# A change to a kernel

A Trainium2 kernel in raw Bass. Each change is traced through the code before it is run; then its result is given, and at the end why.

## The inputs

From the reference program:

~~~python
kernel_name = 'mk_seq_preln_d1_jaxref_r8_72a439'
_drawn_inputs = setup_inputs
def setup_inputs(seed: int=0):
    np.random.seed(seed)
    _w = jnp.asarray
    def _L0_attn_setup():
        import jax, jax.numpy as jnp
        import numpy as np
        B, N, D = (4, 512, 128)
        H, F = (16, 128)
        HD = D // H
        key = jax.random.key(seed)
        k1, k2, k3, k4, k5 = jax.random.split(key, 5)
        x = jax.random.normal(k1, (B, N, D), dtype=jnp.float32)
        W_qkv = jax.random.normal(k2, (3 * D, D), dtype=jnp.float32) * np.sqrt(2.0 / D)
        proj = jax.random.normal(k3, (H, HD, F), dtype=jnp.float32) / np.sqrt(HD)
        W_out = jax.random.normal(k4, (D, D), dtype=jnp.float32) * np.sqrt(2.0 / D)
        b_out = jnp.zeros((D,), dtype=jnp.float32)
        return {'x': x, 'W_qkv': W_qkv, 'proj': proj, 'W_out': W_out, 'b_out': b_out}
    _L0_attn_in = _L0_attn_setup()
    def _L0_ffn_setup():
        import jax, jax.numpy as jnp
        import numpy as np
        EMBED_DIM = 128
        HIDDEN_DIM = 512
        NUM_EXPERTS = 8
        TOP_K = 2
        key = jax.random.key(seed)
        ks = jax.random.split(key, 4)
        std1 = float(np.sqrt(2.0 / EMBED_DIM))
        std2 = float(np.sqrt(2.0 / HIDDEN_DIM))
        x = jax.random.normal(ks[0], (1, 256, EMBED_DIM), dtype=jnp.float32)
        w_router = jax.random.normal(ks[1], (EMBED_DIM, NUM_EXPERTS), dtype=jnp.float32) * 0.02
        w1 = jax.random.normal(ks[2], (NUM_EXPERTS, EMBED_DIM, HIDDEN_DIM), dtype=jnp.float32) * std1
        b1 = jnp.zeros((NUM_EXPERTS, HIDDEN_DIM), dtype=jnp.float32)
        w2 = jax.random.normal(ks[3], (NUM_EXPERTS, HIDDEN_DIM, EMBED_DIM), dtype=jnp.float32) * std2
        b2 = jnp.zeros((NUM_EXPERTS, EMBED_DIM), dtype=jnp.float32)
        return {'x': x, 'w_router': w_router, 'w1': w1, 'b1': b1, 'w2': w2, 'b2': b2}
    _L0_ffn_in = _L0_ffn_setup()
    _d = {'L0_attn_x': _L0_attn_in['x'], 'L0_attn_W_qkv': _L0_attn_in['W_qkv'], 'L0_attn_proj': _L0_attn_in['proj'], 'L0_attn_W_out': _L0_attn_in['W_out'], 'L0_attn_b_out': _L0_attn_in['b_out'], 'L0_ffn_w_router': _L0_ffn_in['w_router'], 'L0_ffn_w1': _L0_ffn_in['w1'], 'L0_ffn_b1': _L0_ffn_in['b1'], 'L0_ffn_w2': _L0_ffn_in['w2'], 'L0_ffn_b2': _L0_ffn_in['b2']}
    _x0 = _d['L0_attn_x']
    _d['L0_attn_x'] = jax.random.normal(jax.random.fold_in(jax.random.key(seed), 1), (8, 256, 128), dtype=_x0.dtype)
    del _x0
    return _d
def setup_inputs(seed=0):
    import zlib
    import numpy as np
    out = dict(_drawn_inputs(seed))
    spreads = {'L0_attn_b_out': (0.0, 0.1), 'L0_ffn_b1': (0.0, 0.377), 'L0_ffn_b2': (0.0, 0.378)}
    factors = {}
    for name, (base, spread) in spreads.items():
        noise = np.random.default_rng([zlib.crc32(name.encode()), seed]).standard_normal(out[name].shape)
        drawn = base * np.exp(spread * noise) if base else spread * noise
        out[name] = jnp.asarray(drawn.astype(out[name].dtype))
    for name, factor in factors.items():
        out[name] = (out[name] * factor).astype(out[name].dtype)
    return out
~~~

## The kernel

This version passes the check below. Parts that the changes do not touch are left out, as marked.

~~~python
import math
from contextlib import ExitStack
import concourse.bass as bass
from concourse import mybir
F32 = mybir.dt.float32
F32R = mybir.dt.float32r
U32 = mybir.dt.uint32
ALU = mybir.AluOpType
ACT = mybir.ActivationFunctionType
AX = mybir.AxisListType
P = 128
D = 128
B, N = 8, 256
T = B * N // P
TPB = N // P
H, HD, F = 16, 8, 128
G = 4
HG = H // G
KS = 97
U = 16
RING = 4
FR = 8
SLOT = 16
CH = 4
TC = T // CH
E, HID = 8, 512
C = HID // P
GT = 512
TG = GT // P
NG = T * P // GT
EPS = 1e-5
LAG = 3
UE = E * C
WARM_UP = 3
CONSTS = 6
def build(nc, x, wqkvT, proj3, woT, bout, wr, wcat, b1, b2, ident, expert_no, gates_dram, out):
    with ExitStack() as ctx:
        def sb(name, shape, dt=F32):
            return ctx.enter_context(nc.sbuf_tensor(name, shape, dt))
        def ps(name, shape):
            return ctx.enter_context(nc.psum_tensor(name, shape, F32))
        def sem(name):
            return ctx.enter_context(nc.semaphore(name))
        ident_s = sb("ident_s", [P, P])
        wqkvT_s = sb("wqkvT_s", [D, 3 * D])
        woT_s = sb("woT_s", [D, D])
        bout_s = sb("bout_s", [P, D])
        proj_st = sb("proj_st", [KS, H * F], F32R)
        wr_s = sb("wr_s", [D, E])
        w_raw = sb("w_raw", [P, 2, 2, HID])
        w_hi = sb("w_hi", [P, 2, E, HID], F32R)
        w_lo = sb("w_lo", [P, 2, E, HID], F32R)
        b1_s = sb("b1_s", [P, E, C])
        b2_s = sb("b2_s", [D, E])
        expert_no_s = sb("expert_no_s", [P, E])
        half_neg = sb("half_neg", [P, TC])
        euler = sb("euler", [P, (TG) * E])
        warm = sb("warm", [P, 1])
        x_all = sb("x_all", [P, T, D])
        stats = sb("stats", [P, T, 6])
        mv = sb("mv", [P, T, 2])
        rstd = sb("rstd", [P, T])
        qk_hi = sb("qk_hi", [D, 2, T * P], F32R)
        qk_lo = sb("qk_lo", [D, 2, T * P], F32R)
        v_all = sb("v_all", [P, T, D])
        v_z = sb("v_z", [P, 2, TPB, H, 2 * SLOT])
        stack = sb("stack", [KS, 2, G, 2, N], F32R)
        exps = sb("exps", [P, RING, 512])
        feats = sb("feats", [P, FR, 512])
        xn = feats[:, 0:2, :].rearrange("p k (j d) -> p k j d", d=D)
        proj_raw = feats[0:KS, 4:8, :].rearrange("p a n -> p (a n)")
        xnT = exps[:, 0:2, :]
        kvT = sb("kvT", [P, 2 * F])
        kv_z = sb("kv_z", [F, H, 2 * SLOT])
        atT = sb("atT", [P, 2 * N])
        rden = sb("rden", [P, TPB * H])
        attn = sb("attn", [P, TPB, D])
        attnT = sb("attnT", [D, N])
        stats2 = sb("stats2", [P, TPB, 6])
        mv2 = sb("mv2", [P, TPB, 2])
        rstd2 = sb("rstd2", [P, TPB])
        x1_cur = sb("x1_cur", [P, 2, TPB, D])
        xn2 = sb("xn2", [P, TPB, D])
        xn2T = v_all[:].rearrange("p t d -> p (t d)")
        lmax = sb("lmax", [P, T])
        lexp = sb("lexp", [P, T, E])
        lsum = sb("lsum", [P, T])
        probs = sb("probs", [P, T, E])
        top8 = sb("top8", [P, T, 8])
        topi = sb("topi", [P, T, 8], U32)
        topf = sb("topf", [P, T, 2])
        chosen = sb("chosen", [P, 2, T, E])
        gate = sb("gate", [P, T, E])
        gate_T = sb("gate_T", [E, 2, GT])
        res = sb("res", [P, TG, D])
        gel = feats[:, 0:4, :]
        acc = feats[:, 4, :]
        gated = feats[:, 6:8, :]
        gate_w = exps[:, 0:2, :]
        gel_hi = qk_hi[:, 0, :].rearrange("p (a n) -> p a n", n=GT)
        gel_lo = qk_lo[:, 0, :].rearrange("p (a n) -> p a n", n=GT)
        x_hi = qk_hi[:, 1, :].rearrange("p (g n) -> p g n", n=GT)
        x_lo = qk_lo[:, 1, :].rearrange("p (g n) -> p g n", n=GT)
        feat_ps = ps("feat_ps", [P, RING, 512])
        kv_ps = ps("kv_ps", [P, 512])
        at_ps = ps("at_ps", [P, 512])
        mix_ps = ps("mix_ps", [P, 512])
        x_ps = ps("x_ps", [P, 512])
        consts_in = sem("consts_in")
        first_in = sem("first_in")
        ones_in = sem("ones_in")
        projw_in = sem("projw_in")
        gate_in = [sem("gate_in_even"), sem("gate_in_odd")]
        w_in = [sem("w_in_even"), sem("w_in_odd")]
        x_in = [sem("x_in_0"), sem("x_in_1"), sem("x_in_rest")]
        pool_set = sem("pool_set")
        zeros_set = sem("zeros_set")
        proj_split = sem("proj_split")
        ln_stats = sem("ln_stats")
        ln_mv = sem("ln_mv")
        ln_veps = sem("ln_veps")
        ln_rstd = sem("ln_rstd")
        ln_xn = sem("ln_xn")
        xb_done = sem("xb_done")
        xnT_ps = sem("xnT_ps")
        xnT_sb = sem("xnT_sb")
        qk_mm = sem("qk_mm")
        v_mm = sem("v_mm")
        hi_done = sem("hi_done")
        lo_done = sem("lo_done")
        v_done = sem("v_done")
        feat_mm = sem("feat_mm")
        exp_done = sem("exp_done")
        feat_done = sem("feat_done")
        feat_used = sem("feat_used")
        vz_done = sem("vz_done")
        kvT_sb = sem("kvT_sb")
        kvz_ps = sem("kvz_ps")
        kvz_sb = sem("kvz_sb")
        atT_sb = sem("atT_sb")
        atok_ps = sem("atok_ps")
        den_done = sem("den_done")
        rden_done = sem("rden_done")
        attn_done = sem("attn_done")
        attnT_ps = sem("attnT_ps")
        attnT_sb = sem("attnT_sb")
        y_mm = sem("y_mm")
        x1_done = sem("x1_done")
        x1_kept = sem("x1_kept")
        l2_stats = sem("l2_stats")
        l2_mv = sem("l2_mv")
        l2_veps = sem("l2_veps")
        l2_rstd = sem("l2_rstd")
        l2_xn = sem("l2_xn")
        xn2T_ps = sem("xn2T_ps")
        xn2T_sb = sem("xn2T_sb")
        logit_mm = sem("logit_mm")
        route = sem("route")
        lexp_done = sem("lexp_done")
        whi_done = sem("whi_done")
# ... lines 161 to 165 left out
        gateT_ps = sem("gateT_ps")
        gateT_sb = sem("gateT_sb")
        gate_out = sem("gate_out")
        hid_mm = sem("hid_mm")
        gelu_done = sem("gelu_done")
        ghi_act = sem("ghi_act")
        ghi_dve = sem("ghi_dve")
        glo_done = sem("glo_done")
        down_mm = sem("down_mm")
        gated_done = sem("gated_done")
        acc_done = sem("acc_done")
        back_ps = sem("back_ps")
        res_done = sem("res_done")
        stored = sem("stored")
        dve_met = sem("dve_met")
        pool_met = sem("pool_met")
        sp_met = sem("sp_met")
        stack_in = [sem("stack_in_even"), sem("stack_in_odd")]
        stack_first = [sem(f"stack_first_{g}") for g in range(G)]
        logits_at = ((0, T - TG, kv_ps), (T - TG, T, at_ps))
        def is_first(b):
            return isinstance(b, int) and b == 0
        def batches(eng, body):
            body(0, 0, 0, True, False, False)
            body(1, 1, 0, True, True, False)
            with eng.Fori(0, B // 2 - 1) as i:
                body(i * 2 + 2, 0, i + 1, True, True, True)
                body(i * 2 + 3, 1, i + 1, True, True, True)
        GATES_AT = {2: 0, 18: 1, 22: 2, 28: 3}
        def xnT_bank(c):
            return x_ps if c % 2 == 0 else kv_ps
        def gate_bank(q):
            return kv_ps if q == 0 else at_ps
        def groups(eng, body):
            body(0, True, False)
            body(1, True, True)
            with eng.Fori(2, NG) as g:
                body(g, True, True)
            body(NG, False, True)
        x1_v = x_all[:].rearrange("p (b j) d -> p b (j d)", j=TPB)
        xn2T_v = xn2T.rearrange("p (b n) -> p b n", n=N)
        block = ctx.enter_context(nc.Block())
        @block.sync
        def _(sp):
            xt = x.rearrange("(t p) d -> p t d", p=P)
            sp.dma_start(x_all[:, 0:TC, :], xt[:, 0:TC, :]).then_inc(x_in[0], 16)
            sp.dma_start(ident_s[:], ident).then_inc(first_in, 16)
            sp.dma_start(wqkvT_s[:], wqkvT).then_inc(first_in, 16)
            sp.dma_start(x_all[:, TC:2 * TC, :], xt[:, TC:2 * TC, :]).then_inc(x_in[1], 16)
            sp.dma_start(proj_raw, proj3).then_inc(projw_in, 16)
            sp.dma_start(x_all[:, 2 * TC:T, :], xt[:, 2 * TC:T, :]).then_inc(x_in[2], 16)
            for k in range(2):
                sp.dma_start(w_raw[:, k, :, :], wcat[k]).then_inc(w_in[k], 16)
            hi_v = qk_hi[:].bitcast(F32).rearrange("p s (b n) -> p s b n", n=N)
            lo_v = qk_lo[:].bitcast(F32).rearrange("p s (b n) -> p s b n", n=N)
            st = stack[:].bitcast(F32)
            def stack_batch(b, k, hi_rows, lo_rows):
                for g in range(G):
                    there = stack_first[g] if is_first(b) else stack_in[k]
                    rows = slice(32 * g, 32 * g + 32)
                    for at, src in ((0, hi_rows), (32, lo_rows), (64, hi_rows)):
                        sp.dma_start(st[at:at + 32, k, g, :, :], src[rows]).then_inc(there, 16)
            sp.dma_start(woT_s[:], woT).then_inc(consts_in, 16)
            sp.dma_start(bout_s[:], bout).then_inc(consts_in, 16)
            sp.dma_start(wr_s[:], wr).then_inc(consts_in, 16)
            sp.dma_start(expert_no_s[:], expert_no).then_inc(consts_in, 16)
            sp.dma_start(b1_s[:], b1).then_inc(consts_in, 16)
            sp.dma_start(b2_s[:], b2).then_inc(consts_in, 16)
            sp.wait_ge(proj_split, 1)
            for k in range(2):
                sp.dma_start(st[96:97, k].rearrange("p g s n -> p (g s n)"),
                             proj_st[96:97, :].bitcast(F32)).then_inc(ones_in, 16)
            sp.wait_ge(hi_done, 1)
            sp.wait_ge(lo_done, 1)
            for b in range(2):
                stack_batch(b, b, hi_v[:, :, b, :], lo_v[:, :, b, :])
            wcat_v = wcat.rearrange("(i k) p w n -> i k p w n", k=2)
            hi_k = qk_hi[:].bitcast(F32).rearrange("p s (i k n) -> p s i k n", n=N, k=2)
            lo_k = qk_lo[:].bitcast(F32).rearrange("p s (i k n) -> p s i k n", n=N, k=2)
            with sp.Fori(1, B // 2) as i:
                for k in range(2):
                    sp.wait_ge(feat_mm, i * (2 * U) + (k - 1) * U)
                    sp.sem_inc(sp_met)
                    sp.wait_ge(hi_done, i + 1)
                    sp.sem_inc(sp_met)
                    sp.wait_ge(lo_done, i + 1)
                    sp.sem_inc(sp_met)
                    stack_batch(i, k, hi_k[:, :, i, k, :], lo_k[:, :, i, k, :])
                    sp.wait_ge(wlo_done, i * 2 + (k - 1))
                    sp.sem_inc(sp_met)
                    sp.dma_start(w_raw[:, k, :, :], wcat_v[i, k]).then_inc(w_in[k], 16)
            ot = out.rearrange("(g t p) d -> g p t d", p=P, t=TG)
            gates_v = gates_dram.rearrange("e (g n) -> e g n", n=GT)
            def gates_out(g):
                sp.wait_ge(gateT_sb, g + 1)
                if g:
                    sp.wait_ge(gate_out, 16 * g)
                sp.dma_start(gates_v[:, g, :], gate_T[:, g % 2, :]).then_inc(gate_out, 16)
            def body(g, units, tail):
                if is_first(g):
                    gates_out(0)
                if units:
                    sp.wait_ge(gate_out, g * 16 + 16)
                    sp.sem_inc(sp_met)
                for e in range(E if units else 4):
                    if units:
                        if not (isinstance(g, int) and g == 0 and e < 2):
                            sp.wait_ge(gated_done, g * E + (e - 1))
                            sp.sem_inc(sp_met)
                        sp.dma_start(gate_w[:, e % 2, :], gates_v[e:e + 1, g, :].to_broadcast((P, GT))
                                     ).then_inc(gate_in[e % 2], 16)
                    if is_first(g) and e >= 5:
                        gates_out(e - 4)
                    if tail and e == 3:
                        sp.wait_ge(res_done, g)
                        sp.sem_inc(sp_met)
                        sp.dma_start(ot[g - 1], res[:]).then_inc(stored, 16)
            groups(sp, body)
            sp.wait_ge(stored, 16 * NG)
        @block.gpsimd
        def _(pool):
            pool.memset(half_neg[:], -0.5).then_inc(pool_set, 1)
            pool.memset(euler[:], math.e).then_inc(pool_set, 1)
            for c in range(CH):
                ts = slice(c * TC, (c + 1) * TC)
                pool.wait_ge(ln_mv, TC * (c + 1))
                pool.tensor_scalar(rstd[:, ts], mv[:, ts, 1], EPS, None, ALU.add).then_inc(ln_veps, 1)
                pool.wait_ge(ln_veps, c + 1)
                pool.wait_ge(pool_set, 1)
                pool.tensor_tensor(rstd[:, ts], rstd[:, ts], half_neg[:], ALU.pow).then_inc(ln_rstd, 1)
            pool.memset(v_z[:], 0.0).then_inc(pool_set, 1)
            pool.memset(kv_z[:], 0.0).then_inc(pool_set, 1)
            pool.wait_ge(pool_set, 3)
            ones_at = v_z[:].rearrange("p k j (s l h) c -> p l (k j s) h c", s=2, l=2)
            for l in range(2):
                pool.memset(ones_at[:, l, :, :, SLOT * l + HD], 1.0).then_inc(pool_set, 1)
            v_src = v_all[:].rearrange("p (b j) (s l h d) -> p b l (j s) h d", j=TPB, s=2, l=2, h=HG)
            def body(b, k, r, units, tail, norm):
                if units:
                    pool.wait_ge(v_done, r + 1)
                    pool.sem_inc(pool_met)
                    if not (isinstance(b, int) and b < 2):
                        pool.wait_ge(feat_used, b * U - (2 * U - 8))
                        pool.sem_inc(pool_met)
                    for l in range(2):
                        dst = v_z[:, k, :, :, :].rearrange("p j (s l h) c -> p l (j s) h c", s=2, l=2)
                        pool.tensor_copy(dst[:, l, :, :, SLOT * l:SLOT * l + HD], v_src[:, b, l]).then_inc(vz_done, 1)
                if norm:
                    pool.wait_ge(x1_done, b - 1)
                    pool.sem_inc(pool_met)
                    pool.wait_ge(l2_mv, b * 2 - 2)
                    pool.sem_inc(pool_met)
                    pool.tensor_scalar(rstd2[:], mv2[:, :, 1], EPS, None, ALU.add).then_inc(l2_veps, 1)
                    pool.wait_ge(l2_veps, b - 1)
                    pool.tensor_tensor(rstd2[:], rstd2[:], half_neg[:, 0:TPB], ALU.pow).then_inc(l2_rstd, 1)
                    pool.wait_ge(l2_rstd, b - 1)
                    pool.sem_inc(pool_met)
                    for j in range(TPB):
                        pool.tensor_scalar(xn2[:, j, :], x1_cur[:, k, j, :], mv2[:, j, 0:1], rstd2[:, j:j + 1],
                                           ALU.subtract, ALU.mult).then_inc(l2_xn, 1)
                    pool.tensor_copy(x1_v[:, b - 2, :], x1_cur[:, k].rearrange("p j d -> p (j d)")).then_inc(x1_kept, 1)
                if is_first(b):
                    pool.wait_ge(consts_in, 16 * CONSTS)
                    pool.wait_ge(ln_xn, T)
                    pool.tensor_tensor(x_all[:], x_all[:],
                                       bout_s[:].rearrange("p (o d) -> p o d", o=1).to_broadcast((P, T, D)),
                                       ALU.add).then_inc(xb_done, 1)
                if units:
                    pool.wait_ge(whi_done, b * 2 + 2)
                    pool.tensor_tensor(w_lo[:, :, b, :], w_raw[:, k, :, :], w_hi[:, :, b, :].bitcast(F32),
                                       ALU.subtract).then_inc(wlo_done, 1)
            batches(pool, body)
            def x_lo_of(g):
                pool.wait_ge(xhi_done, g + 1)
                pool.tensor_tensor(x_lo[:, g, :], xn2T[:, g * GT:(g + 1) * GT], x_hi[:, g, :].bitcast(F32),
                                   ALU.subtract).then_inc(xlo_done, 1)
            x_lo_of(0)
            body(B, 0, B // 2, False, True, True)
            body(B + 1, 1, B // 2, False, False, True)
            x_lo_of(1)
# ... lines 346 to 364 left out
        def _(dve):
            def stats_of(c):
                for t in range(c * TC, (c + 1) * TC):
                    dve.bn_stats(stats[:, t, :], x_all[:, t, :]).then_inc(ln_stats, 1)
                dve.wait_ge(ln_stats, (c + 1) * TC)
                for t in range(c * TC, (c + 1) * TC):
                    dve.bn_aggr(mv[:, t, :], stats[:, t, :]).then_inc(ln_mv, 1)
            def norm_of(c):
                dve.wait_ge(ln_rstd, c + 1)
                if c >= 2:
                    dve.wait_ge(xnT_ps, c - 1)
                for j in range(TC):
                    t = c * TC + j
                    dve.tensor_scalar(xn[:, c % 2, j, :], x_all[:, t, :], mv[:, t, 0:1], rstd[:, t:t + 1],
                                      ALU.subtract, ALU.mult).then_inc(ln_xn, 1)
            def lo_of(c):
                dve.wait_ge(hi_done, c + 1)
                cs = slice(c * TC * P, (c + 1) * TC * P)
                dve.tensor_tensor(qk_lo[:, :, cs], feat_ps[:, 2 * (c % 2):2 * (c % 2) + 2, :],
                                  qk_hi[:, :, cs].bitcast(F32), ALU.subtract).then_inc(lo_done, 1)
            dve.memset(atT[:], 0.0).then_inc(zeros_set, 1)
            dve.wait_ge(x_in[0], 16)
            stats_of(0)
            dve.wait_ge(x_in[1], 16)
            stats_of(1)
            norm_of(0)
            dve.wait_ge(x_in[2], 16)
            stats_of(2)
            norm_of(1)
# ... lines 394 to 397 left out
            lo_of(1)
            dve.wait_ge(proj_split, 1)
            dve.tensor_tensor(proj_st[64:96, :], proj_raw[64:96, :], proj_st[64:96, :].bitcast(F32),
                              ALU.subtract).then_inc(proj_split, 1)
            lo_of(2)
            lo_of(3)
            by_head = mix_ps[:].rearrange("p (t c) -> p t c", c=SLOT)
            def l2_stats_of(b, k):
                dve.wait_ge(x1_done, b + 1)
                dve.sem_inc(dve_met)
                for j in range(TPB):
                    dve.bn_stats(stats2[:, j, :], x1_cur[:, k, j, :]).then_inc(l2_stats, 1)
            def l2_mv_of(b):
                dve.wait_ge(l2_stats, b * 2 + 2)
                dve.sem_inc(dve_met)
                for j in range(TPB):
                    dve.bn_aggr(mv2[:, j, :], stats2[:, j, :]).then_inc(l2_mv, 1)
            def den_of(b):
                dve.wait_ge(atok_ps, b + 1)
                dve.tensor_scalar(rden[:], by_head[:, :, HD], 1e-8, None, ALU.add).then_inc(den_done, 1)
            def rden_of(b):
                dve.wait_ge(den_done, b + 1)
                dve.reciprocal(rden[:], rden[:]).then_inc(rden_done, 1)
            def attn_of(b):
                dve.wait_ge(rden_done, b + 1)
                dve.tensor_tensor(attn[:].rearrange("p j (h d) -> p (j h) d", d=HD), by_head[:, :, 0:HD],
                                  rden[:].rearrange("p (t o) -> p t o", o=1).to_broadcast((P, TPB * H, HD)),
                                  ALU.mult).then_inc(attn_done, 1)
            def x1_of(b, k):
                dve.wait_ge(y_mm, b + 1)
                dve.tensor_tensor(x1_cur[:, k].rearrange("p j d -> p (j d)"), mix_ps[:, 0:TPB * D], x1_v[:, b, :],
                                  ALU.add).then_inc(x1_done, 1)
            def body(b, k, r, units, tail, norm):
                for u in range(U):
                    dve.wait_ge(exp_done, b * U + (u + 1))
                    if not (isinstance(b, int) and b * U + u < FR):
                        dve.wait_ge(feat_used, b * U + (u + 1 - FR))
                    dve.scalar_tensor_tensor(out=feats[:, u % FR, :], in0=exps[:, u % RING, :], scalar=1.0,
                                             in1=feat_ps[:, u % RING, :], op0=ALU.min, op1=ALU.max
                                             ).then_inc(feat_done, 1)
# ... lines 438 to 455 left out
            def link(ins):
                nonlocal step
                step += 1
                ins.then_inc(route, 1)
                dve.wait_ge(route, step)
            def over_experts(t, n):
                return t.rearrange("p (t o) -> p t o", o=1).to_broadcast((P, n, E))
            def shifted_of(r):
                t0, t1, bank = logits_at[r]
                lg = bank[:, 0:(t1 - t0) * E].rearrange("p (t e) -> p t e", e=E)
                dve.wait_ge(logit_mm, t1)
                link(dve.tensor_reduce(lmax[:, t0:t1], lg, AX.X, ALU.max))
                dve.tensor_tensor(lexp[:, t0:t1, :], lg, over_experts(lmax[:, t0:t1], t1 - t0),
                                  ALU.subtract).then_inc(shifted, 1)
            def probs_of(r):
                t0, t1, _ = logits_at[r]
                dve.wait_ge(lexp_done, r + 1)
                link(dve.tensor_reduce(lsum[:, t0:t1], lexp[:, t0:t1, :], AX.X, ALU.add))
                link(dve.reciprocal(lsum[:, t0:t1], lsum[:, t0:t1]))
                link(dve.tensor_tensor(probs[:, t0:t1, :], lexp[:, t0:t1, :],
                                       over_experts(lsum[:, t0:t1], t1 - t0), ALU.mult))
            def largest_of(t0, t1):
                for t in range(t0, t1):
                    ins = dve.max(top8[:, t, :], probs[:, t, :])
                link(ins)
                for t in range(t0, t1):
                    ins = dve.max_index(topi[:, t, :], top8[:, t, :], probs[:, t, :])
                link(ins)
                link(dve.tensor_copy(topf[:, t0:t1, :], topi[:, t0:t1, 0:2]))
            def gates_of(t0, t1):
                en = expert_no_s[:].rearrange("p (o e) -> p o e", o=1).to_broadcast((P, t1 - t0, E))
                for c in range(2):
                    link(dve.tensor_tensor(chosen[:, c, t0:t1, :], en,
                                           topf[:, t0:t1, c:c + 1].to_broadcast((P, t1 - t0, E)), ALU.is_equal))
                link(dve.tensor_tensor(chosen[:, 0, t0:t1, :], chosen[:, 0, t0:t1, :], chosen[:, 1, t0:t1, :],
                                       ALU.add))
                dve.tensor_tensor(gate[:, t0:t1, :], probs[:, t0:t1, :], chosen[:, 0, t0:t1, :],
                                  ALU.mult).then_inc(gates_done, 1)
# ... lines 494 to 499 left out
            attn_of(B - 1)
            x1_g = x_all[:].rearrange("p (g t) d -> p g (t d)", t=TG)
            def body(g, units, tail):
                for u in range(UE):
# ... lines 504 to 524 left out
                        if not (isinstance(g, int) and g == 0 and u < 4):
                            dve.wait_ge(down_mm, g * UE + (u - 3))
                        dve.tensor_copy(gel_hi[:, c, :], gel[:, c, :]).then_inc(ghi_dve, 1)
                        dve.wait_ge(ghi_act, g * (UE // 2) + (u // 2 + 1))
                        dve.tensor_tensor(gel_lo[:, c - 1, :], gel[:, c - 1, :], gel_hi[:, c - 1, :].bitcast(F32),
                                          ALU.subtract).then_inc(glo_done, 1)
                        dve.wait_ge(ghi_dve, g * (UE // 2) + (u // 2 + 1))
                        dve.tensor_tensor(gel_lo[:, c, :], gel[:, c, :], gel_hi[:, c, :].bitcast(F32),
                                          ALU.subtract).then_inc(glo_done, 1)
                    if u % C == 3 and (units or u == 3) and not (u == 3 and not tail):
                        q = (u - 7) // C
                        ee, n = q % E, g * E + q
                        dve.wait_ge(down_mm, g * UE + (C * q + C))
                        dve.wait_ge(gate_in[ee % 2], g * (16 * E // 2) + 16 * (q // 2 + 1))
                        if ee == 0:
                            if tail:
                                dve.wait_ge(back_ps, g)
                        elif not (isinstance(g, int) and g == 0 and ee < 3):
                            dve.wait_ge(acc_done, g * 7 + {1: 0, 2: -1, 7: -2}.get(ee, ee - 2))
                        dve.scalar_tensor_tensor(out=acc if ee == 0 else gated[:, ee % 2, :],
                                                 in0=(x_ps, mix_ps)[ee % 2][:], scalar=b2_s[:, ee:ee + 1],
                                                 in1=gate_w[:, ee % 2, :], op0=ALU.add, op1=ALU.mult
                                                 ).then_inc(gated_done, 1)
                    if tail and u == 9:
                        dve.wait_ge(back_ps, g)
                        if isinstance(g, int) and g == 1:
                            dve.wait_ge(x1_kept, B)
                        else:
                            dve.wait_ge(stored, g * 16 - 16)
                        dve.tensor_tensor(res[:].rearrange("p t d -> p (t d)"), kv_ps[:], x1_g[:, g - 1, :],
                                          ALU.add).then_inc(res_done, 1)
            groups(dve, body)
        @block.scalar
        def _(act):
            def xnT_of(c):
                act.wait_ge(xnT_ps, c + 1)
                if c >= 2:
                    act.wait_ge(v_mm, c - 1)
                act.copy(xnT[:, c % 2, :], xnT_bank(c)[:]).then_inc(xnT_sb, 1)
            def hi_of(c):
                act.wait_ge(qk_mm, c + 1)
                act.copy(qk_hi[:, :, c * TC * P:(c + 1) * TC * P],
                         feat_ps[:, 2 * (c % 2):2 * (c % 2) + 2, :]).then_inc(hi_done, 1)
            def v_of(c):
                act.wait_ge(v_mm, c + 1)
                act.copy(v_all[:, c * TC:(c + 1) * TC, :],
                         mix_ps[:].rearrange("p (t d) -> p t d", d=D)).then_inc(v_done, 1)
            xnT_of(0)
            act.wait_ge(projw_in, 16)
            act.copy(proj_st[:], proj_raw).then_inc(proj_split, 1)
            hi_of(0)
            xnT_of(1)
            v_of(0)
            for c in range(1, CH):
                if c + 1 < CH:
                    xnT_of(c + 1)
                hi_of(c)
                if c + 1 < CH:
                    v_of(c)
            def atT_of(b):
                act.wait_ge(feat_used, b * U + U)
                act.copy(atT[:], at_ps[:]).then_inc(atT_sb, 1)
            def attnT_of(b):
                act.wait_ge(attnT_ps, b + 1)
                act.copy(attnT[:], at_ps[:, 0:N]).then_inc(attnT_sb, 1)
            def xn2T_of(b):
                act.wait_ge(xn2T_ps, b + 1)
                act.copy(xn2T_v[:, b, :], at_ps[:, N:2 * N]).then_inc(xn2T_sb, 1)
            def body(b, k, r, units, tail, norm):
                for u in range(U):
                    if units:
                        act.wait_ge(feat_mm, b * U + (u + 1))
                        act.activation(exps[:, u % RING, :], feat_ps[:, u % RING, :], ACT.Exp,
                                       bias=-1.0).then_inc(exp_done, 1)
                    if is_first(b) and u == 1:
                        v_of(CH - 1)
                    if tail and u == 5:
                        atT_of(b - 1)
                    if norm and u == 10:
                        xn2T_of(b - 2)
                    if units and u in (2, 3):
                        w = u - 2
                        act.wait_ge(w_in[k], r * 16 + 16)
                        act.copy(w_hi[:, w, b, :], w_raw[:, k, w, :]).then_inc(whi_done, 1)
                    if units and u == 11:
                        act.wait_ge(feat_used, b * U + 8)
                        act.copy(kvT[:], kv_ps[:, 0:2 * F]).then_inc(kvT_sb, 1)
                    if tail and u == 12:
                        attnT_of(b - 1)
                    if units and u == 13:
                        act.wait_ge(kvz_ps, b + 1)
                        src = kv_ps[:, 2 * F:4 * F].rearrange("p (s h l c) -> p l s h c", s=2, h=HG, l=2)
                        dst = kv_z[:].rearrange("p (s l h) c -> p l s h c", s=2, l=2)
                        for l in range(2):
                            cp = act.copy(dst[:, l, :, :, SLOT * l:SLOT * l + SLOT], src[:, l])
                        cp.then_inc(kvz_sb, 1)
            act.wait_ge(pool_set, 4)
            batches(act, body)
            def x_hi_of(g):
                act.wait_ge(xn2T_sb, 2 * g + 2)
                act.copy(x_hi[:, g, :], xn2T[:, g * GT:(g + 1) * GT]).then_inc(xhi_done, 1)
            x_hi_of(0)
            t1 = logits_at[0][1]
            act.wait_ge(shifted, 1)
            act.activation(lexp[:, 0:t1, :], lexp[:, 0:t1, :], ACT.Exp).then_inc(lexp_done, 1)
            act.wait_ge(pool_set, 1)
            act.activation(warm[:], half_neg[:, 0:1], ACT.Gelu_apprx_tanh)
            atT_of(B - 1)
            def body(g, units, tail):
                for u in range(UE if units else 0):
# ... lines 635 to 648 left out
                    if c % 2 == 1:
                        act.wait_ge(gelu_done, g * UE + u)
                        if not (isinstance(g, int) and g == 0 and u < 5):
                            act.wait_ge(down_mm, g * UE + (u - 4))
                        act.copy(gel_hi[:, c - 1, :], gel[:, c - 1, :]).then_inc(ghi_act, 1)
                    if is_first(g) and u - 1 in GATES_AT:
                        q = GATES_AT[u - 1]
                        act.wait_ge(gateT_ps, q + 1)
                        if q >= 2:
                            act.wait_ge(gate_out, 16 * (q - 1))
                        act.copy(gate_T[:, q % 2, :], gate_bank(q)[0:E, :]).then_inc(gateT_sb, 1)
            groups(act, body)
        @block.tensor
        def _(pe):
            pe.wait_ge(zeros_set, 1)
            for _ in range(WARM_UP):
                pe.matmul(mix_ps[:], atT[:, 0:P], atT[:], start=True, stop=True)
            pe.wait_ge(first_in, 32)
            def xnT_of(c):
                pe.wait_ge(ln_xn, TC * (c + 1))
                if c >= 2:
                    pe.wait_ge(xnT_sb, c - 1)
                for j in range(TC):
                    mm = pe.transpose(xnT_bank(c)[:, j * P:(j + 1) * P], xn[:, c % 2, j, :], ident_s[:])
                mm.then_inc(xnT_ps, 1)
            def qk_of(c):
                pe.wait_ge(xnT_sb, c + 1)
                if c >= 2:
                    pe.wait_ge(lo_done, c - 1)
                for s in range(2):
                    mm = pe.matmul(feat_ps[:, 2 * (c % 2) + s, :], wqkvT_s[:, s * D:(s + 1) * D], xnT[:, c % 2, :],
                                   start=True, stop=True)
                mm.then_inc(qk_mm, 1)
            def v_of(c):
                if c:
                    pe.wait_ge(v_done, c)
                for j in range(TC):
                    mm = pe.matmul(mix_ps[:, j * D:(j + 1) * D], xnT[:, c % 2, j * P:(j + 1) * P],
                                   wqkvT_s[:, 2 * D:3 * D], start=True, stop=True)
                mm.then_inc(v_mm, 1)
            xnT_of(0)
            qk_of(0)
            xnT_of(1)
            v_of(0)
            for c in range(1, CH):
                if c + 1 < CH:
                    xnT_of(c + 1)
                qk_of(c)
                if c + 1 < CH:
                    v_of(c)
            pe.wait_ge(proj_split, 2)
            pe.wait_ge(ones_in, 2 * 16)
            pe.wait_ge(lo_done, CH - 1)
            def feature(k, u):
                bank = u % RING
                if u < 8:
                    g, j = u // 2, u % 2
                    mm = pe.matmul(feat_ps[:, bank, :], stack[:, k, g, 1, j * P:(j + 1) * P],
                                   proj_st[:, g * 512:(g + 1) * 512], start=True, stop=True)
                else:
                    for h in (2 * (u - 8), 2 * (u - 8) + 1):
                        mm = pe.matmul(feat_ps[:, bank, (h % 2) * N:(h % 2 + 1) * N],
                                       proj_st[:, h * F:(h + 1) * F], stack[:, k, h // HG, 0, :],
                                       start=True, stop=True)
                mm.then_inc(feat_mm, 1)
            def kv_round(k, u):
                g, j = u // 2, u % 2
                for h in range(HG):
                    mm = pe.matmul(kv_ps[32 * h:32 * h + 32, (g // 2) * F:(g // 2 + 1) * F],
                                   v_z[:, k, j, HG * g + h, :], feats[:, u, h * F:(h + 1) * F],
                                   start=(g % 2 == 0 and j == 0), stop=(g % 2 == 1 and j == 1))
                mm.then_inc(feat_used, 1)
            def attn_round(g):
                for h in range(HG):
                    mm = pe.matmul(at_ps[32 * h:32 * h + 32, (g // 2) * N:(g // 2 + 1) * N],
                                   kv_z[:, HG * g + h, :], feats[:, 2 * g + h // 2, (h % 2) * N:(h % 2 + 1) * N],
                                   start=(g % 2 == 0), stop=(g % 2 == 1))
                mm.then_inc(feat_used, 2)
            def atok_of(b):
                pe.wait_ge(atT_sb, b + 1)
                for j in range(TPB):
                    for s in range(2):
                        mm = pe.transpose(mix_ps[:, (2 * j + s) * P:(2 * j + s + 1) * P],
                                          atT[:, s * N + j * P:s * N + (j + 1) * P], ident_s[:])
                mm.then_inc(atok_ps, 1)
            def attnT_of(b):
                pe.wait_ge(attn_done, b + 1)
                for j in range(TPB):
                    mm = pe.transpose(at_ps[:, j * P:(j + 1) * P], attn[:, j, :], ident_s[:])
                mm.then_inc(attnT_ps, 1)
            def y_of(b):
                pe.wait_ge(attnT_sb, b + 1)
                for j in range(TPB):
                    mm = pe.matmul(mix_ps[:, j * D:(j + 1) * D], attnT[:, j * P:(j + 1) * P], woT_s[:],
                                   start=True, stop=True)
                mm.then_inc(y_mm, 1)
            def xn2T_of(b):
                pe.wait_ge(l2_xn, b * 2 + 2)
                for j in range(TPB):
                    mm = pe.transpose(at_ps[:, N + j * P:N + (j + 1) * P], xn2[:, j, :], ident_s[:])
                mm.then_inc(xn2T_ps, 1)
            def body(b, k, r, units, tail, norm):
                if not is_first(b):
                    pe.wait_ge(stack_in[k], r * (12 * 16) + 12 * 16 * k)
                for u in range(U):
                    if is_first(b) and u == 2:
                        pe.wait_ge(lo_done, CH)
                    if is_first(b) and u < 8 and u % 2 == 0:
                        pe.wait_ge(stack_first[u // 2], 3 * 16)
# ... lines 758 to 761 left out
                    if is_first(b) and u == 0:
                        v_of(CH - 1)
                    if tail and u in (2, 3, 4):
                        attn_round(u - 1)
# ... lines 766 to 792 left out
            def logits_of(r):
                t0, t1, bank = logits_at[r]
                pe.wait_ge(xn2T_sb, t1 // TPB)
                for t in range(t0, t1):
                    mm = pe.matmul(bank[:, (t - t0) * E:(t - t0 + 1) * E], xn2T[:, t * P:(t + 1) * P], wr_s[:],
                                   start=True, stop=True)
                    mm.then_inc(logit_mm, 1)
# ... lines 800 to 804 left out
            def up(g, u):
                e, c = u // C, u % C
                lhs = slice(c * P, (c + 1) * P)
                for i, (w, xs) in enumerate(((w_hi, x_hi), (w_hi, x_lo), (w_lo, x_hi))):
                    mm = pe.matmul(feat_ps[:, c, :], w[:, 0, e, lhs], xs[:, g, :], start=(i == 0), stop=(i == 2))
                mm.then_inc(hid_mm, 1)
# ... lines 811 to 827 left out
            def back_of(part, start, stop):
                for t in range(TG):
                    mm = pe.matmul(kv_ps[:, t * P:(t + 1) * P], part[:, t * P:(t + 1) * P], ident_s[:],
                                   start=(start and t == 0), stop=(stop and t == TG - 1))
                return mm
# ... lines 833 to 850 left out
                        xn2T_of(B - 2)
                    if is_first(g) and u == 3:
                        pe.wait_ge(xn2T_sb, B - 1)
                        attnT_of(B - 1)
                    if is_first(g) and u == 4:
                        y_of(B - 1)
                    if is_first(g) and u == 11:
                        xn2T_of(B - 1)
                    if is_first(g) and u == 15:
                        logits_of(1)
                    if is_first(g) and u in GATES_AT:
                        q = GATES_AT[u]
                        pe.wait_ge(gates_done, (1, 2, 2, 3)[q])
                        if q == 1:
                            pe.wait_ge(shifted, 2)
                        if q >= 2:
                            pe.wait_ge(gateT_sb, q)
                        for t in range(TG):
                            mm = pe.transpose(gate_bank(q)[0:E, t * P:(t + 1) * P], gate[:, 4 * q + t, :], ident_s[:])
                        mm.then_inc(gateT_ps, 1)
                    if tail and u == 7:
                        if units:
                            if not (isinstance(g, int) and g == 1):
                                pe.wait_ge(res_done, g - 1)
                            pe.wait_ge(acc_done, g * 7)
                            for t in range(TG):
                                mm = pe.transpose(kv_ps[:, t * P:(t + 1) * P], acc[:, t * P:(t + 1) * P], ident_s[:])
                        else:
                            pe.wait_ge(gated_done, g * E - 1)
                            back_of(gated[:, 0, :], False, False)
                            pe.wait_ge(gated_done, g * E)
                            mm = back_of(gated[:, 1, :], False, True)
                        mm.then_inc(back_ps, 1)
            groups(pe, body)
_OUT = (B, N, D)
def kernel(L0_attn_x, L0_attn_W_qkv, L0_attn_proj, L0_attn_W_out, L0_attn_b_out, L0_ffn_w_router,
           L0_ffn_w1, L0_ffn_b1, L0_ffn_w2, L0_ffn_b2):
    import numpy as np
    import concourse.bacc as bacc
    from concourse.bass_utils import run_bass_kernel_spmd
    proj = np.asarray(L0_attn_proj)
    proj3 = np.zeros((3, HG, HD, G, HG, F), proj.dtype)
    for j in range(HG):
        proj3[:, j, :, :, j, :] = proj.reshape(G, HG, HD, F)[:, j].transpose(1, 0, 2)
    w1 = np.asarray(L0_ffn_w1)
    w2 = np.asarray(L0_ffn_w2).reshape(E, C, P, D).transpose(0, 2, 1, 3).reshape(E, P, C * D)
    arrays = {
        "x": np.asarray(L0_attn_x).reshape(T * P, D),
        "wqkvT": np.asarray(L0_attn_W_qkv).T,
        "proj3": np.concatenate([proj3.reshape(96, H * F), np.ones((1, H * F), proj.dtype)]),
        "woT": np.asarray(L0_attn_W_out).T.reshape(2, 2, HG, HD, D).transpose(0, 2, 1, 3, 4).reshape(D, D),
        "bout": np.tile(np.asarray(L0_attn_b_out).reshape(1, D), (P, 1)),
        "wr": np.asarray(L0_ffn_w_router),
        "wcat": np.stack([w1, w2], axis=2),
        "b1": np.asarray(L0_ffn_b1).reshape(E, C, P).transpose(2, 0, 1),
        "b2": np.asarray(L0_ffn_b2).T,
        "ident": np.eye(P, dtype=np.float32),
        "expert_no": np.tile(np.arange(E, dtype=np.float32), (P, 1)),
    }
    arrays = {k: np.ascontiguousarray(v) for k, v in arrays.items()}
    nc = bacc.Bacc("TRN2", target_bir_lowering=False, num_devices=1)
    args = [nc.dram_tensor(k, v.shape, mybir.dt.from_np(v.dtype), kind="ExternalInput").ap() for k, v in arrays.items()]
    out = nc.dram_tensor("out", (T * P, D), F32, kind="ExternalOutput").ap()
    gates_dram = nc.dram_tensor("gates_dram", (E, T * P), F32, kind="Internal").ap()
    build(nc, *args, gates_dram, out)
    r = run_bass_kernel_spmd(nc, [arrays], core_ids=[0])
    return r.results[0]["out"].reshape(B, N, D)
~~~

## The check

Each version is built for the chip and then run in the instruction-level simulator with its race detector on. The run must end, and the outputs must be finite and agree with the reference within bounds. A version can fail by a data race, a semaphore race, a deadlock, NaN or inf, wrong values, a read of memory that it has not written, or a refusal by the build. The simulator fills memory that was never written with NaN and refuses most reads of bytes that still belong to an earlier tile.

## Change 1, to the kernel above

~~~diff
--- before.py
+++ after.py
@@ -68,7 +68,7 @@
         exps = sb("exps", [P, RING, 512])
         feats = sb("feats", [P, FR, 512])
         xn = feats[:, 0:2, :].rearrange("p k (j d) -> p k j d", d=D)
-        proj_raw = feats[0:KS, 4:8, :].rearrange("p a n -> p (a n)")
+        proj_raw = feats[0:KS - 1, 4:8, :].rearrange("p a n -> p (a n)")
         xnT = exps[:, 0:2, :]
         kvT = sb("kvT", [P, 2 * F])
         kv_z = sb("kv_z", [F, H, 2 * SLOT])
@@ -108,7 +108,7 @@
         x_ps = ps("x_ps", [P, 512])
         consts_in = sem("consts_in")
         first_in = sem("first_in")
-        ones_in = sem("ones_in")
+        ones_set = sem("ones_set")
         projw_in = sem("projw_in")
         gate_in = [sem("gate_in_even"), sem("gate_in_odd")]
         w_in = [sem("w_in_even"), sem("w_in_odd")]
@@ -212,8 +212,8 @@
             sp.dma_start(ident_s[:], ident).then_inc(first_in, 16)
             sp.dma_start(wqkvT_s[:], wqkvT).then_inc(first_in, 16)
             sp.dma_start(x_all[:, TC:2 * TC, :], xt[:, TC:2 * TC, :]).then_inc(x_in[1], 16)
+            sp.dma_start(x_all[:, 2 * TC:T, :], xt[:, 2 * TC:T, :]).then_inc(x_in[2], 16)
             sp.dma_start(proj_raw, proj3).then_inc(projw_in, 16)
-            sp.dma_start(x_all[:, 2 * TC:T, :], xt[:, 2 * TC:T, :]).then_inc(x_in[2], 16)
             for k in range(2):
                 sp.dma_start(w_raw[:, k, :, :], wcat[k]).then_inc(w_in[k], 16)
             hi_v = qk_hi[:].bitcast(F32).rearrange("p s (b n) -> p s b n", n=N)
@@ -231,10 +231,6 @@
             sp.dma_start(expert_no_s[:], expert_no).then_inc(consts_in, 16)
             sp.dma_start(b1_s[:], b1).then_inc(consts_in, 16)
             sp.dma_start(b2_s[:], b2).then_inc(consts_in, 16)
-            sp.wait_ge(proj_split, 1)
-            for k in range(2):
-                sp.dma_start(st[96:97, k].rearrange("p g s n -> p (g s n)"),
-                             proj_st[96:97, :].bitcast(F32)).then_inc(ones_in, 16)
             sp.wait_ge(hi_done, 1)
             sp.wait_ge(lo_done, 1)
             for b in range(2):
@@ -286,6 +282,11 @@
         def _(pool):
             pool.memset(half_neg[:], -0.5).then_inc(pool_set, 1)
             pool.memset(euler[:], math.e).then_inc(pool_set, 1)
+            pool.wait_ge(pool_set, 2)
+            pool.memset(proj_st[96:97, :].bitcast(F32), 1.0).then_inc(ones_set, 1)
+            pool.wait_ge(ones_set, 1)
+            pool.memset(stack[96:97, 0].bitcast(F32).rearrange("p g s n -> p (g s n)"), 1.0).then_inc(ones_set, 1)
+            pool.wait_ge(ones_set, 2)
             for c in range(CH):
                 ts = slice(c * TC, (c + 1) * TC)
                 pool.wait_ge(ln_mv, TC * (c + 1))
@@ -293,6 +294,9 @@
                 pool.wait_ge(ln_veps, c + 1)
                 pool.wait_ge(pool_set, 1)
                 pool.tensor_tensor(rstd[:, ts], rstd[:, ts], half_neg[:], ALU.pow).then_inc(ln_rstd, 1)
+            pool.wait_ge(ln_rstd, CH)
+            pool.memset(stack[96:97, 1].bitcast(F32).rearrange("p g s n -> p (g s n)"), 1.0).then_inc(ones_set, 1)
+            pool.wait_ge(ones_set, 3)
             pool.memset(v_z[:], 0.0).then_inc(pool_set, 1)
             pool.memset(kv_z[:], 0.0).then_inc(pool_set, 1)
             pool.wait_ge(pool_set, 3)
@@ -571,7 +575,7 @@
                          mix_ps[:].rearrange("p (t d) -> p t d", d=D)).then_inc(v_done, 1)
             xnT_of(0)
             act.wait_ge(projw_in, 16)
-            act.copy(proj_st[:], proj_raw).then_inc(proj_split, 1)
+            act.copy(proj_st[0:KS - 1, :], proj_raw).then_inc(proj_split, 1)
             hi_of(0)
             xnT_of(1)
             v_of(0)
@@ -697,7 +701,7 @@
                 if c + 1 < CH:
                     v_of(c)
             pe.wait_ge(proj_split, 2)
-            pe.wait_ge(ones_in, 2 * 16)
+            pe.wait_ge(ones_set, 3)
             pe.wait_ge(lo_done, CH - 1)
             def feature(k, u):
                 bank = u % RING
@@ -897,7 +901,7 @@
     arrays = {
         "x": np.asarray(L0_attn_x).reshape(T * P, D),
         "wqkvT": np.asarray(L0_attn_W_qkv).T,
-        "proj3": np.concatenate([proj3.reshape(96, H * F), np.ones((1, H * F), proj.dtype)]),
+        "proj3": proj3.reshape(96, H * F),
         "woT": np.asarray(L0_attn_W_out).T.reshape(2, 2, HG, HD, D).transpose(0, 2, 1, 3, 4).reshape(D, D),
         "bout": np.tile(np.asarray(L0_attn_b_out).reshape(1, D), (P, 1)),
         "wr": np.asarray(L0_ffn_w_router),
~~~

### Trace

1. The hunks, in order.
 - `proj_raw` shrinks from 97 to 96 partitions of `feats[.., 4:8, :]`.
 - Semaphore `ones_in` becomes `ones_set`.
 - On the sync queue, the `x_all[:, 2 * TC:T, :]` load moves ahead of the `proj_raw` load.
 - On the sync queue, `wait_ge(proj_split, 1)` and two DMAs into `stack` partition 96 go away.
 - GpSimd gains a wait on `pool_set` 2, a memset of `proj_st[96:97, :]`, a memset of `stack[96:97, 0]`, and waits on `ones_set` 1 and 2.
 - GpSimd gains, after the rstd loop, a wait on `ln_rstd` CH, a memset of `stack[96:97, 1]` and a wait on `ones_set` 3.
 - The ScalarE copy into `proj_st` is cut to rows 0 to 95.
 - TensorE waits `ones_set` 3 in place of `ones_in` 32.
 - The host array `proj3` loses its row of ones.

2. Shapes of the load. `proj3.reshape(96, H * F)` takes 3·4·8 = 96 rows and 16·128 = 2048 columns. `proj_raw` is `feats[0:96, 4:8, :]`, 4·512 = 2048 columns per partition. The DMA `sp.dma_start(proj_raw, proj3)` has matching shapes. `act.copy(proj_st[0:KS - 1, :], proj_raw)` is 96 × 2048 on both sides. The DVE residual uses `proj_raw[64:96, :]` and `proj_st[64:96, :]`, both inside 96 rows. These agree.

3. Who writes `proj_st` row 96 now? ScalarE no longer does. The line is `pool.memset(proj_st[96:97, :].bitcast(F32), 1.0).then_inc(ones_set, 1)`, 2048 elements of 1.0. The old source of this row was the host array of ones, so the value is the same. The reader is every `feature` matmul: `proj_st[:, g * 512:(g + 1) * 512]` and `proj_st[:, h * F:(h + 1) * F]` take all 97 partitions. TensorE passes `pe.wait_ge(ones_set, 3)` before the first `feature`, so the first memset has completed by then.

4. Who writes `stack` row 96? The slots are k = 0 and k = 1, each G·2·N = 4·2·256 = 2048 elements. Slot 0 is filled by the second memset, slot 1 by the third. `stack_batch` writes only `st[at:at + 32, ...]` for at = 0, 32, 64, so partitions 0 to 95. For b = 0, 1 and for a later batch such as 4 (slot 0) or 7 (slot 1), row 96 stays 1.0, as it did when a DMA wrote it once. The slots also need covering in the first eight units, where the stationary operand is `stack[:, k, g, 1, ...]`, and in the last eight, where the moving operand is `stack[:, k, h // HG, 0, :]`. Both indices of the s axis are inside each 2048-element memset.

5. Can a memset of `stack` row 96 collide with the running DMAs into the same tensor? The DMA rows end at partition 95 and the memset starts at partition 96. The bytes are disjoint. Likewise the copy into `proj_st` rows 0 to 95 and the DVE write of rows 64 to 95 miss row 96. No earlier reader of either row 96 is printed, since the two removed DMAs were the only early readers of `proj_st` row 96.

6. Semaphore counts of `ones_set`. Only GpSimd increments it. First memset: 1, followed by `wait_ge(ones_set, 1)`. Second: 2, followed by `wait_ge(ones_set, 2)`. Third: 3, followed by `wait_ge(ones_set, 3)`. TensorE's wait on 3 can be met only after all three. Each increment follows the wait on the one before, so different increments cannot meet the same wait.

7. Was something else held by the removed `sp.wait_ge(proj_split, 1)`? Below it the queue waits `hi_done` 1 and `lo_done` 1, then issues `stack_batch` for b = 0 and 1. Those read columns 0 to 511 of `qk_hi` and `qk_lo`, which chunk 0 of TC·P = 4·128 = 512 columns fills. They read nothing of `proj_raw` or `proj_st`. Later SP work in the loop waits on `feat_mm`, which follows TensorE's `proj_split` 2. So the removed wait covered only the two removed DMAs. The remaining waits on `proj_split` are DVE's 1 and TensorE's 2, with one increment by ScalarE and one by DVE after its own wait on 1.

8. The swapped loads: each has its own semaphore, `x_in[2]` and `projw_in`. Their destinations, `x_all` tiles 8 to 15 and `feats` slots 4 to 7, are disjoint. The `xn` view uses slots 0 and 1 only. ScalarE still waits `projw_in` 16, the full count that the Trainium skill's DMA page asks for before data is taken as landed. Order between them carries nothing.

9. Does reuse of `feats[:, 4:8]` remain safe? DVE writes slot 4 first at u = 4 of batch 0 after `exp_done`, which comes from a `feature` matmul after `proj_split` 2, so both readers of `proj_raw` have finished. Row 96 of those slots is now never loaded early, and a DVE write fills all 128 partitions before a printed matmul uses them.

10. Could GpSimd's added waits stall the program? `wait_ge(pool_set, 2)` is met by the two memsets just above. `wait_ge(ln_rstd, CH)` needs 4, and the loop's four `pow` instructions give it. The loop waits `ln_mv` up to 16, from DVE. TensorE reaches `ones_set` 3 only after `xnT_of` and `qk_of` of its four chunks, which themselves need `ln_xn` and hence all four `ln_rstd`. The third memset needs nothing from TensorE beyond those chunks: DVE's `norm_of(2)` needs `xnT_ps` 1, produced before TensorE's new wait. DVE lines between `norm_of(1)` and `lo_of(1)` are left out, but TensorE's chunk order on the printed lines ends before the wait. No cycle appears.

11. `pool_set` counts: half_neg 1, euler 2, v_z 3, kv_z 4, then two more. The added memsets increment a different semaphore, so `pool.wait_ge(pool_set, 3)` and ScalarE's 4 mean what they meant. The extra wait on 2 makes the early ones stricter.

12. Legality of the new operands. GpSimd memset into SBUF is allowed, PSUM is not touched, and the start partition is 96. Partial indexing followed by `rearrange` already occurs in `x1_cur[:, k].rearrange(...)`. The F32 view of an F32R tensor raises a question: do the matmuls require an F32R-typed producer? Rows 0 to 95 of `stack` are written through `stack[:].bitcast(F32)` by DMA, so an F32-typed write is accepted there; whether an engine's memset is treated alike, the Trainium skill does not say. The value 1.0 needs no rounding, so the numbers cannot shift.

13. Timing on GpSimd: the rstd chunks may start after two one-partition memsets, each 2048 elements long. That costs time only, since DVE waits on `ln_rstd`.

14. Weighing: no certain fault is found. The riskiest new access is TensorE's read of row 96 in `stack` slot 1, written latest; `pe.wait_ge(ones_set, 3)` closes it. The remaining doubt is a builder rule on an F32 memset feeding an F32R matmul. The forecast is a pass.

Verdict before the run: it passes the check (chance of passing: 84 in 100).

### Result

The version passed the check. It also gave the right result on a Trainium2 chip.

## Why change 1 passed

A near version failed with a data race:

~~~text
RaceCondition: Serialization hazard (Pool instruction with Q7 core 6 writing SBUF partitions 96-111 then Pool instruction with Q7 core 0 writing SBUF partitions 96-111): the earlier instruction is Pool instruction #6 and engine Pool is only synchronized with Pool instructions through #4 when the current instruction issues; two Q7 cores both reading, or both writing, the same 16 SBUF partitions at the same time can corrupt data and hang the Pool engine (seen on trn2 hardware). Make the Pool engine wait for the earlier instruction's completion before it issues the current one.
Earlier instruction:
[cut]
~~~

From that version to this one:

~~~diff
--- before.py
+++ after.py
@@ -283,6 +283,9 @@
             pool.memset(half_neg[:], -0.5).then_inc(pool_set, 1)
             pool.memset(euler[:], math.e).then_inc(pool_set, 1)
-            pool.memset(stack[96:97].bitcast(F32).rearrange("p k g s n -> p (k g s n)"), 1.0).then_inc(ones_set, 1)
+            pool.wait_ge(pool_set, 2)
             pool.memset(proj_st[96:97, :].bitcast(F32), 1.0).then_inc(ones_set, 1)
+            pool.wait_ge(ones_set, 1)
+            pool.memset(stack[96:97, 0].bitcast(F32).rearrange("p g s n -> p (g s n)"), 1.0).then_inc(ones_set, 1)
+            pool.wait_ge(ones_set, 2)
             for c in range(CH):
                 ts = slice(c * TC, (c + 1) * TC)
@@ -292,4 +295,7 @@
                 pool.wait_ge(pool_set, 1)
                 pool.tensor_tensor(rstd[:, ts], rstd[:, ts], half_neg[:], ALU.pow).then_inc(ln_rstd, 1)
+            pool.wait_ge(ln_rstd, CH)
+            pool.memset(stack[96:97, 1].bitcast(F32).rearrange("p g s n -> p (g s n)"), 1.0).then_inc(ones_set, 1)
+            pool.wait_ge(ones_set, 3)
             pool.memset(v_z[:], 0.0).then_inc(pool_set, 1)
             pool.memset(kv_z[:], 0.0).then_inc(pool_set, 1)
@@ -696,5 +702,5 @@
                     v_of(c)
             pe.wait_ge(proj_split, 2)
-            pe.wait_ge(ones_set, 2)
+            pe.wait_ge(ones_set, 3)
             pe.wait_ge(lo_done, CH - 1)
             def feature(k, u):
~~~

The place that could most easily have broken is the added memsets' placing on GpSimd. `memset(euler[:], math.e)` starts at partition 0, so core 6 writes partitions 96-111. `memset(proj_st[96:97, :]...)` starts at 96, so core 0 takes that group. By the message, two Q7 cores both reading or both writing the same 16 partitions at once can corrupt data and hang Pool; it names partitions and asks for no shared bytes. The Trainium skill's GPSIMD page adds that consecutive Pool instructions are no barrier between cores.

In the near version `memset(stack[96:97]...)` followed the two start-0 memsets with no wait. The message gives core 6 writing, then core 0; the pair is likely one of `half_neg` or `euler` (likely `euler`) and that memset. Here `pool.wait_ge(pool_set, 2)` completes both first.

The other transitions are closed as well. `wait_ge(ones_set, 1)` separates the two start-96 memsets, which use the same core and so are no such pair; `wait_ge(ones_set, 2)` precedes the start-0 `rstd` work. `wait_ge(ln_rstd, CH)` precedes the slot 1 memset, and `wait_ge(ones_set, 3)` stands before `memset(v_z[:], 0.0)`. Dropping any one of these alone is not run. TensorE's `wait_ge(ones_set, 3)` then covers all three rows of ones.

The trace in hindsight. The outcome was reached without the real risk: no step asks which Q7 cores touch partitions 96-111. Steps 3, 4 and 6 soundly close who writes row 96 and the count of `ones_set`; step 11 sees the wait on `pool_set` 2 only as making earlier waits "stricter". Step 14 is false in "The riskiest new access is TensorE's read of row 96": the near run fails on Pool's writes at start 96 after writes at start 0, which `wait_ge(pool_set, 2)` closes. The result settles step 12's doubt: the F32-typed memset feeding F32R matmuls is accepted and right, on the chip too. Step 10 admits that DVE lines are left out; the run showed no deadlock.

To carry over. When Pool compute instructions with different start partitions are put next to each other, count the Q7 cores from each start partition and check that a wait on the earlier one's completion stands between any two that reach the same 16 partitions through different cores, even when their bytes are disjoint.
